# Two adaptively modulated transformer layers, each attention then a GELU MLP

A Trainium2 kernel in raw Bass, and a series of changes to it. Each change is traced through the code, then its result is given.

The kernel runs two layers over 8 batches of 256 tokens, each layer an attention phase and then an MLP phase. The attention phase is a software pipeline: in one step `Stages` names batches n, a, b, c and t, which are normalised, projected to queries and keys, given score maxima and values, put through the softmax, and projected out. Every engine has its own program, those of TensorE, ScalarE, VectorE and GpSimd cut into 16 slots per step, and the programs meet only through counting semaphores. TensorE writes the PSUM banks, ScalarE and VectorE empty them, and the DMA queue's program copies the split queries and keys into `stack`, whose two halves alternate by batch parity. Layer 0 forms its scores in token groups and reads its values from `v_group`; layer 1 forms them head by head and reads `v_sb`.

## The inputs

The reference program's inputs, by name, type and shape:

~~~text
x: float32 [8, 256, 288]
cond_1152: float32 [8, 288]
L0_cond_qkv_w: float32 [288, 864]
L0_cond_qkv_b: float32 [864]
L0_cond_proj_w: float32 [288, 288]
L0_cond_proj_b: float32 [288]
L0_cond_fc1_w: float32 [288, 1152]
L0_cond_fc1_b: float32 [1152]
L0_cond_fc2_w: float32 [1152, 288]
L0_cond_fc2_b: float32 [288]
L0_cond_ada_w: float32 [288, 1728]
L0_cond_ada_b: float32 [1728]
L1_cond_g1: float32 [1]
L1_cond_g2: float32 [1]
L1_cond_qkv_w: float32 [864, 288]
L1_cond_qkv_b: float32 [864]
L1_cond_qg: float32 [1]
L1_cond_kg: float32 [1]
L1_cond_proj_w: float32 [288, 288]
L1_cond_proj_b: float32 [288]
L1_cond_fc1_w: float32 [1152, 288]
L1_cond_fc1_b: float32 [1152]
L1_cond_fc2_w: float32 [288, 1152]
L1_cond_fc2_b: float32 [288]
L1_cond_ada_w: float32 [1728, 288]
L1_cond_ada_b: float32 [1728]
~~~

## The kernel

This version passes the check below. Parts that the changes do not touch are left out, as marked.

~~~python
from contextlib import ExitStack
import numpy as np
import concourse.bass as bass
from concourse import mybir
F32 = mybir.dt.float32
F32R = mybir.dt.float32r
U32 = mybir.dt.uint32
I32 = mybir.dt.int32
ALU = mybir.AluOpType
ACT = mybir.ActivationFunctionType
AX = mybir.AxisListType
P = 128
NB = 8
FREE = 2
TOK = 256
NT = TOK // P
D = 288
H = 16
DH = D // H
F = 4 * D
NM = F // P
REM = D - 2 * P
KREM = 3 * REM + 2
BH = 7
BLK = BH * DH
TAILH = H - 2 * BH
TAIL = BLK - TAILH * DH
KSUM = 96
GH = 4
NG = H // GH
SLOTS = 16
TG = TOK // 32
STACK_DMAS = 12
NGT = TOK // TG
MROW = 3 * DH
BIG = 2.0 ** 100
ADA_KIND = 2 * P + 3 * REM
ADA = 4 * ADA_KIND + 2 * D
EPS0 = 1e-6
EPS1 = 1e-12
LN_SET = "natural_log_exp_and_others"
BANK_MAX, BANK_ST, BANK_AV, BANK_A, BANK_C = (0, 1), (2, 3), 4, (5, 6), 7
BANK_F1, BANK_F2 = (0, 1, 2), (3, 4)
def wait(eng, sem, value):
    if isinstance(value, int) and value <= 0:
        return
    eng.wait_ge(sem, value)
def held(eng, value):
    return value if isinstance(value, int) else eng.to_reg(value)
class Batch:
    def __init__(self, layer, pair, offset):
        self.pair, self.par = pair + offset // 2, offset % 2
        self.first = isinstance(self.pair, int) and self.pair == 0 and self.par == 0
        b = self.pair * 2 + self.par
        self.n = b + layer * NB
        self.qa = b + 2 * layer * NB
        self.qm = b + (2 * layer + 1) * NB
        self.layer = layer
        self.b = b
NORM = (1, 1)
Z_T = (8, 5)
SPLIT_H = (12, 9)
QK = ((0, 2), (0, 2))
HEADS_T = (4, 10)
V = (10, 7)
PROJECT = ((0, 2), (9, 13))
PROB_V, GROUP_PACE = (3, 5), (2, 4)
O_COPY, SUMS, RECIP, DIVIDE = 1, 2, 3, 4
def groups_at(layer, st, s, after):
    got = []
    for g in range(NG):
        at = PROB_V[layer] + GROUP_PACE[layer] * g + after
        if at == s and st.has_c:
            got.append((st.c, g))
        if at == s + SLOTS and st.has_t:
            got.append((st.t, g))
    return got
def attention_steps(eng, step):
    for i in (-3, -2, -1, 0):
        step(0, i)
    with eng.Fori(0, 2) as k:
        for i in (1, 2):
            step(k, i)
    for i in (5, 6, 7, 8):
        step(0, i)
def mlp_steps(eng, step):
# ... lines 87 to 91 left out
    for i in (6, 7):
        step(0, i)
def max_heads(s):
    return [h for h in range(H) if 4 + h * 12 // H == s]
class Stages:
    def __init__(self, layer, k, i):
        self.n, self.a, self.b, self.c, self.t = (Batch(layer, k, i + o) for o in (3, 2, 1, 0, -1))
        self.has_n, self.has_a, self.has_b = i + 3 <= 7, 0 <= i + 2 <= 7, 0 <= i + 1 <= 7
        self.has_c, self.has_t = 0 <= i <= 7, i >= 1
def token_group(u, half, c):
    return 16 * half + GH * u + c
def build(nc, A, out):
    with ExitStack() as ctx:
        sb = lambda name, shape, dt=F32: ctx.enter_context(nc.sbuf_tensor(name, shape, dt))
        sem = lambda name: ctx.enter_context(nc.semaphore(name))
# ... lines 107 to 135 left out
        with ExitStack() as at:
            sa = lambda name, shape, dt=F32: at.enter_context(nc.sbuf_tensor(name, shape, dt))
# ... lines 138 to 157 left out
        with ExitStack() as ml:
            sm = lambda name, shape, dt=F32: ml.enter_context(nc.sbuf_tensor(name, shape, dt))
# ... lines 160 to 164 left out
        with ExitStack() as ad:
            sd = lambda name, shape, dt=F32: ad.enter_context(nc.sbuf_tensor(name, shape, dt))
# ... lines 167 to 177 left out
        v_dram = nc.dram_tensor("v_scratch", (2, TOK, D), F32, kind="Internal").ap()
        ps = ctx.enter_context(nc.psum_tensor("ps", [P, 8, 512], F32))
        gates_dram = nc.dram_tensor("gates_scratch", (2, NB, 2, D), F32, kind="Internal").ap()
# ... lines 181 to 224 left out
        def chunk_base(layer, phase):
            return 10 * layer + 4 * phase
        def chunk_end(layer, phase):
            return chunk_base(layer, phase) + (4 if phase == 0 else 6)
# ... lines 229 to 237 left out
        def _(sp):
# ... lines 239 to 246 left out
            def load_gate(B, phase):
                if phase == 0:
                    if isinstance(B.b, int) and B.b < 2:
                        wait(sp, f2g_done, NT * (NB * B.layer - 1 + B.b) if B.layer else 0)
                    else:
                        wait(sp, res_done, (B.n - 1) * NT)
                elif isinstance(B.b, int) and B.b < 2:
                    sp.wait_ge(res_done, NT * (NB * (B.layer + 1) - 1 + B.b))
                else:
# ... lines 256 to 259 left out
            def stack_rows(B, side, free):
                made = held(sp, B.n * 3 + (side + 1))
                if side == 0:
                    wait(sp, st_ps, free)
                sp.wait_ge(qkhi_done, made)
                hi = qk_hi[0:BLK, side, :, :].rearrange("p a t -> p (a t)").bitcast(F32)
                lo = qk_lo[0:BLK, side, :, :].rearrange("p a t -> p (a t)").bitcast(F32)
                for r, part in zip((0, 1, 2) if side == 0 else (0, 2, 1), (hi, hi, lo)):
                    if part is lo:
                        sp.wait_ge(qklo_done, made)
                    to = stack[DH * r:DH * r + DH, B.par, side, 0:2 * BH, :].rearrange("d (h a) t -> d h (a t)", a=2)
                    sp.dma_start(to.bitcast(F32), part).then_inc(stack_in[B.par], 16)
            def stack_tail(B, free):
                made = held(sp, B.n * 3 + 3)
                wait(sp, st_ps, free)
                sp.wait_ge(qkhi_done, made)
                hi = qk_hi[TAIL:BLK, 2, :, :].bitcast(F32)
                lo = qk_lo[TAIL:BLK, 2, :, :].bitcast(F32)
                to = lambda r, side: stack[DH * r:DH * r + DH, B.par, side, 2 * BH:H, :].bitcast(F32)
                sp.dma_start(to(0, 0), hi[:, 0, :]).then_inc(stack_in[B.par], 16)
                sp.dma_start(to(0, 1), hi[:, 1, :]).then_inc(stack_in[B.par], 16)
                sp.dma_start(to(1, 0), hi[:, 0, :]).then_inc(stack_in[B.par], 16)
                sp.dma_start(to(2, 1), hi[:, 1, :]).then_inc(stack_in[B.par], 16)
                sp.wait_ge(qklo_done, made)
                sp.dma_start(to(2, 0), lo[:, 0, :]).then_inc(stack_in[B.par], 16)
                sp.dma_start(to(1, 1), lo[:, 1, :]).then_inc(stack_in[B.par], 16)
            def max_row(B, half):
                sp.wait_ge(negmax_done, B.n * 2 + (half + 1))
                sp.dma_start(stack[KSUM:KSUM + 1, B.par, 0, 8 * half:8 * half + 8, :].bitcast(F32),
                             negmax[:, half, :].bitcast(F32)).then_inc(maxrow_in[half], 16)
            def v_to_dram(B):
                sp.wait_ge(v_done, (B.n + 1) * NT)
                sp.dma_start(v_dram[B.par].rearrange("(t p) d -> p t d", t=NT), v_rows[:, :, :]
                             ).then_inc(vrow_out, 16)
            def v_to_groups(B):
                sp.wait_ge(vrow_out, (B.n + 1) * 16)
                sp.dma_start(v_group[:, B.par, :, 0:DH],
                             v_dram[B.par].rearrange("(j g) (h d) -> h j g d", j=TG, h=H)).then_inc(v_in[B.par], 16)
            def max_row_tok(B):
                sp.wait_ge(negmax_done, B.n * 2 + 2)
                for half in range(2):
                    sp.dma_start(stack[KSUM:KSUM + 1, B.par, 0, 8 * half:8 * half + 8, :].bitcast(F32),
                                 negmax_tok[64 * half:64 * half + 64, :].bitcast(F32)).then_inc(maxrow_in[half], 16)
            def attention(layer):
                def step(k, i):
                    st = Stages(layer, k, i)
                    if layer == 1 and st.has_c:
                        max_row(st.c, 1)
                    if st.has_c:
                        load_gate(st.c, 0)
                    if layer == 1 and st.has_b:
                        max_row(st.b, 0)
                    if st.has_a:
                        if i == -2:
                            sp.wait_ge(zeroed, 6 if layer == 0 else 10)
                        full = H if layer == 0 else 2 * BH
                        stack_rows(st.a, 0, st.c.n * H + full if st.has_c else 0)
                        stack_rows(st.a, 1, 0)
                        stack_tail(st.a, st.c.n * H + H if st.has_c else 0)
                    if layer == 0 and st.has_b:
                        v_to_dram(st.b)
                        max_row_tok(st.b)
                        v_to_groups(st.b)
                attention_steps(sp, step)
            def mlp(layer):
                def step(k, i):
                    if i >= 0:
                        f = Batch(layer, k, i)
                        load_gate(f, 1)
                mlp_steps(sp, step)
            sp.dma_start(c_t[:, :, :], A["c_t"]).then_inc(ada_in, 16)
# ... lines 331 to 358 left out
            for layer in range(2):
                attention(layer)
                sp.wait_ge(av_ps, NG * NB * (layer + 1))
                load_weights(layer, 1)
                sp.wait_ge(x_att, NT * NB * (layer + 1) + FREE)
# ... lines 364 to 447 left out
            def mlp(layer):
                def step(k, i):
                    d, e, f = Batch(layer, k, i + 2), Batch(layer, k, i + 1), Batch(layer, k, i)
                    if i + 2 <= 7:
                        norm_scale(d, 1)
                    if 0 <= i + 1 <= 7:
                        g_low(e, 0)
                    if i + 2 <= 7:
                        h_lo(d, 1)
                    if 0 <= i:
                        add_mlp(f, 0)
                    if 0 <= i + 1 <= 7:
                        g_low(e, 1)
                        g_low(e, 2)
                    if 0 <= i:
                        add_mlp(f, 1)
                mlp_steps(pool, step)
# ... lines 465 to 482 left out
        def _(act):
            def split_hi(layer, phase):
                if phase == 1:
                    act.wait_ge(av_ps, NG * NB * (layer + 1))
                for c, (src, hi, _lo) in enumerate(chunks(layer, phase)):
                    k = chunk_base(layer, phase) + c
                    act.wait_ge(w_in[k % 2], 16 * (k // 2 + 1))
                    act.activation(hi, stage[:, k % 2, 0:src.shape[1]], ACT.Copy).then_inc(w_hi, 1)
            def modulate(B, phase):
                q = q_of(B, phase)
                wait(act, hs_rem, q)
                wait(act, hs_lo, q)
                for blk in range(3):
                    rows = P if blk < 2 else 3 * REM
                    act.wait_ge(zt_ps, q * 2 + (1 if blk < 2 else 2))
                    src = ps[0:rows, BANK_A[0], blk * TOK:(blk + 1) * TOK] if blk < 2 else ps[0:rows, BANK_A[1], 0:TOK]
                    act.activation(y[0:rows, blk, :], src, ACT.Identity,
                                   bias=mod[0:rows, B.layer, 2 * phase, blk, B.pair, B.par:B.par + 1],
                                   scale=mod[0:rows, B.layer, 2 * phase + 1, blk, B.pair, B.par:B.par + 1]
                                   ).then_inc(y_done, 1)
            def qk_out(B, t, side):
                act.wait_ge(qk_ps, B.n * 4 + (2 * t + side + 1))
                if t == 0 and side == 0:
                    wait(act, qkt_ps, B.n * 3)
                bank = BANK_A[side]
                act.activation(qk_row[:, t, side * D:(side + 1) * D], ps[:, bank, 0:D], ACT.Copy
                               ).then_inc(row_done, 1)
            def squares(B, t):
                m = B.n - NB
                act.wait_ge(row_done, B.n * 4 + (2 * t + 2))
                wait(act, ss_done, m * NT + t)
                act.activation(sq[:, :], qk_row[:, t, :], ACT.Square).then_inc(sq_done, 1)
            def heads_out(B, unit):
                act.wait_ge(qkt_ps, B.n * 3 + (unit + 1))
                wait(act, qklo_done, B.n * 3 - 2 + unit if isinstance(B.n, int) else B.n * 3 + (unit - 2))
                rows, bank = BLK, BANK_A[unit % 2]
                if unit < 2:
                    act.activation(qk_y[0:rows, unit, :, :].rearrange("p a t -> p (a t)"), ps[0:rows, bank, :],
                                   ACT.Copy, scale=qk_gain[0:rows, B.layer, unit:unit + 1]).then_inc(qky_done, 1)
                else:
                    act.activation(qk_y[0:rows, 2, 0, :], ps[0:rows, bank, 0:TOK], ACT.Copy,
                                   scale=qk_gain[0:rows, B.layer, 0:1])
                    act.activation(qk_y[0:rows, 2, 1, :], ps[0:rows, bank, TOK:2 * TOK], ACT.Copy,
                                   scale=qk_gain[0:rows, B.layer, 1:2]).then_inc(qky_done, 1)
            def negate_max(B, half):
                act.wait_ge(maxt_ps, (B.n - NB) * 2 + (half + 1))
                wait(act, maxrow_in[half], B.n * 16)
                act.activation(negmax[:, half, :], ps[0:8, BANK_AV, TOK:2 * TOK], ACT.Copy, scale=-1.0
                               ).then_inc(negmax_done, 1)
            def negate_max_tok(B):
                act.wait_ge(max_done, B.n * H + H)
                for half in range(2):
                    wait(act, maxrow_in[half], B.n * 16)
                act.activation(negmax_tok[:, :], mx_tok[:, :], ACT.Copy, scale=-1.0).then_inc(negmax_done, 2)
            def exps_tok(B, e):
                act.wait_ge(st_ps, B.n * H + 2 * e + 2)
                wait(act, av_ps, B.n * NG + (e // 2 - 1))
                act.activation(prob[:, e % 4 * 2:e % 4 * 2 + 2, 0, :],
                               ps[:, BANK_ST[e % 2], :].rearrange("p (a t) -> p a t", a=2), ACT.Exp
                               ).then_inc(exp_done, 2)
            def exps(B, h):
                act.wait_ge(st_ps, B.n * H + (h + 1))
                g = h // GH
                wait(act, av_ps, B.n * NG + (g - 1))
                act.activation(prob[:, h % (2 * GH), :, :].rearrange("p a t -> p (a t)"),
                               ps[:, BANK_ST[h % 2], :], ACT.Exp).then_inc(exp_done, 1)
            def o_copy(B, g):
                act.wait_ge(av_ps, B.n * NG + (g + 1))
                wait(act, oy_done, B.n * NG + (g - 1))
                act.activation(o_sb[:, g % 2, :], ps[:, BANK_AV, 0:TOK], ACT.Copy).then_inc(o_done, 1)
            def reciprocals(B, g):
                act.wait_ge(sum_ps, B.n * NG + (g + 1))
# ... lines 555 to 559 left out
            def attention(layer):
                def step(k, i):
                    st = Stages(layer, k, i)
                    if not (i > 1 and isinstance(k, int)) and i != 2:
                        act.preload_act_table_set(LN_SET)
                    for s in range(SLOTS):
                        if st.has_c and layer == 0 and s < 8:
                            exps_tok(st.c, s)
                        if st.has_c and layer == 1:
                            exps(st.c, s)
                        for g in groups_at(layer, st, s, O_COPY):
# ... lines 571 to 573 left out
                        if st.has_n and s == Z_T[layer] + 1:
                            modulate(st.n, 0)
                        if st.has_a and s - 1 in QK[layer]:
                            t = QK[layer].index(s - 1)
                            qk_out(st.a, t, 0)
                            qk_out(st.a, t, 1)
                        if st.has_a and layer == 1 and s - 2 in QK[layer]:
                            squares(st.a, QK[layer].index(s - 2))
                        if st.has_a and HEADS_T[layer] + 1 <= s < HEADS_T[layer] + 4:
                            heads_out(st.a, s - HEADS_T[layer] - 1)
                        if st.has_b and layer == 0 and s == 12:
                            negate_max_tok(st.b)
                        if layer == 1 and st.has_c and s == 4:
                            negate_max(st.c, 1)
                        if layer == 1 and st.has_b and s == 12:
                            negate_max(st.b, 0)
                attention_steps(act, step)
            def gelus(B, m):
                j = m // 3
                act.wait_ge(f1_ps, B.n * NM + (m + 1))
                if m % 3 == 0:
                    wait(act, glo_done, B.n * 3 + (j - 1))
# ... lines 596 to 598 left out
            def mlp(layer):
                def step(k, i):
                    d, e = Batch(layer, k, i + 2), Batch(layer, k, i + 1)
                    if i == -2:
                        split_hi(layer, 1)
                    if i == -1:
                        act.wait_ge(x_att, NT * NB * (layer + 1) + FREE)
                    if 0 <= i + 1 <= 7:
                        for m in range(5):
                            gelus(e, m)
                    if i + 2 <= 7:
                        modulate(d, 1)
                    if 0 <= i + 1 <= 7:
                        for m in range(5, NM):
                            gelus(e, m)
                mlp_steps(act, step)
# ... lines 615 to 628 left out
        def _(dve):
# ... lines 630 to 667 left out
            def h_hi(B, phase):
                q = q_of(B, phase)
                dve.wait_ge(y_done, (q + 1) * 3)
                if phase == 0:
                    wait(dve, v_ps, B.n * NT - NT if isinstance(B.n, int) else B.n * NT + (-NT))
                dve.tensor_copy(hs[:, B.par, 0:3, :], y[:, :, :]).then_inc(hs_hi, 1)
                dve.wait_ge(hs_hi, q + 1)
                rem = hs[:, B.par, 2, :]
                dve.scalar_tensor_tensor(out=rem, in0=rem.bitcast(F32), scalar=mask_x[:, 0:1], in1=y[:, 2, :],
                                         op0=ALU.mult, op1=ALU.add).then_inc(hs_rem, 1)
            def v_out(B, t):
                dve.wait_ge(v_ps, B.n * NT + (t + 1))
                wait(dve, av_ps, B.n * NG - NG if isinstance(B.n, int) else B.n * NG + (-NG))
                if B.layer == 0:
                    wait(dve, vrow_out, B.n * 16)
                    dve.tensor_copy(v_rows[:, t, :], ps[:, BANK_A[t], 0:D]).then_inc(v_done, 1)
                    return
                dve.tensor_copy(v_sb[:, B.par, t, :, 0:DH],
                                ps[:, BANK_A[t], 0:D].rearrange("p (h d) -> p h d", h=H)).then_inc(v_done, 1)
            def head_sums(B, t):
                m = B.n - NB
                dve.wait_ge(sq_done, m * NT + (t + 1))
                if t == 0:
                    wait(dve, norm_done, m * NT)
                for side in range(2):
                    dve.tensor_reduce(ss[:, t, side * H:side * H + 2 * BH].rearrange("p (b h) -> p b h", b=2),
                                      sq[:, side * D:side * D + 2 * BLK].rearrange("p (b d h) -> p b h d", b=2, d=DH),
                                      AX.X, ALU.add)
                    last = dve.tensor_reduce(ss[:, t, side * H + 2 * BH:(side + 1) * H],
                                             sq[:, side * D + 2 * BLK:(side + 1) * D].rearrange("p (d h) -> p h d", d=DH),
                                             AX.X, ALU.add)
                last.then_inc(ss_done, 1)
            def rsqrt_heads(B):
                m = B.n - NB
                dve.wait_ge(ss_done, (m + 1) * NT)
                chain = [0]
                def link(ins):
                    chain[0] += 1
                    ins.then_inc(rs_chain, 1)
                    dve.wait_ge(rs_chain, m * 12 + chain[0])
                link(dve.tensor_scalar(ss[:, :, :], ss[:, :, :], EPS1 * EPS1, None, ALU.max))
                link(dve.tensor_scalar(rt[:, :, :].bitcast(U32), ss[:, :, :].bitcast(U32), 1, None,
                                       ALU.logical_shift_right))
                link(dve.tensor_scalar(rs[:, :, :].bitcast(I32), rt[:, :, :].bitcast(I32), -1.0, float(0x5F3759DF),
                                       ALU.mult, ALU.add))
                for _ in range(3):
                    link(dve.tensor_tensor(rt[:, :, :], rs[:, :, :], ss[:, :, :], ALU.mult))
                    link(dve.scalar_tensor_tensor(out=rt[:, :, :], in0=rt[:, :, :], scalar=-0.5, in1=rs[:, :, :],
                                                  op0=ALU.mult, op1=ALU.mult))
                    link(dve.scalar_tensor_tensor(out=rs[:, :, :], in0=rt[:, :, :], scalar=1.5, in1=rs[:, :, :],
                                                  op0=ALU.add, op1=ALU.mult))
            def qk_high(B, unit):
                rows = BLK
                dve.wait_ge(qky_done, B.n * 3 + (unit + 1))
                if unit == 0:
                    first = isinstance(B.n, int) and B.n == 0
                    if not first:
                        other = 1 - B.par
                        dve.wait_ge(stack_in[other], stack_count(B, -1))
                dve.tensor_copy(qk_hi[0:rows, unit, :, :], qk_y[0:rows, unit, :, :]).then_inc(qkhi_done, 1)
            def head_max(B, h):
                dve.wait_ge(max_ps, B.n * H + (h + 1))
                if h == 0:
                    wait(dve, maxt_ps, (B.n - NB) * 2)
                dve.tensor_reduce(mx[:, :, h], ps[:, BANK_MAX[h % 2], :].rearrange("p (a t) -> p a t", a=NT),
                                  AX.X, ALU.max).then_inc(max_done, 1)
            def group_max(B, e):
                dve.wait_ge(max_ps, B.n * H + 2 * e + 2)
                if e == 0:
                    wait(dve, negmax_done, B.n * 2)
                g = token_group(e // 2, e % 2, 0)
                dve.tensor_reduce(mx_tok[:, g:g + GH], ps[:, BANK_MAX[e % 2], :].rearrange("p (a t) -> p a t", a=GH),
                                  AX.X, ALU.max).then_inc(max_done, 2)
            def divide(B, g):
                G = B.n * NG
# ... lines 743 to 746 left out
                if g == 0:
                    wait(dve, proj_ps, B.n * NT - NT if isinstance(B.n, int) else B.n * NT + (-NT))
                dve.tensor_copy(o_hi[:, B.par, g, :], o_y[:, g % 2, :]).then_inc(ohi_done, 1)
            def gated(B, t):
                dve.wait_ge(proj_ps, B.n * NT + (t + 1))
                if t == 0:
                    dve.wait_ge(gate_in[B.par], gate_count(B, 0))
                if B.layer == 1 and isinstance(B.b, int) and B.b == 0:
                    dve.wait_ge(x_mlp, NT * NB)
                dve.wait_ge(x_att, B.n * NT + (t + 1 - NT + FREE))
                dve.tensor_tensor(res[:, t, :], ps[:, BANK_C, 0:D], gate[:, B.par, :], ALU.mult).then_inc(res_done, 1)
            def attention(layer):
                def step(k, i):
                    st = Stages(layer, k, i)
                    for s in range(SLOTS):
# ... lines 762 to 764 left out
                            stats(st.n, 0)
                        if st.has_n and s == NORM[layer] + 2:
                            normalize(st.n, 0)
                        for g in groups_at(layer, st, s, DIVIDE):
                            divide(*g)
                        if st.has_n and s == SPLIT_H[layer]:
                            h_hi(st.n, 0)
                        if st.has_t and s - 1 in PROJECT[layer]:
                            gated(st.t, PROJECT[layer].index(s - 1))
                        if st.has_b and s == V[layer] + 1:
                            v_out(st.b, 0)
                            v_out(st.b, 1)
                        if st.has_a and layer == 1 and s - 3 in QK[layer]:
                            head_sums(st.a, QK[layer].index(s - 3))
                        if st.has_a and layer == 1 and s == 6:
                            rsqrt_heads(st.a)
                        if st.has_a and HEADS_T[layer] + 2 <= s < HEADS_T[layer] + 5:
                            qk_high(st.a, s - HEADS_T[layer] - 2)
                        if st.has_b and layer == 0 and 4 <= s < 12:
                            group_max(st.b, s - 4)
                        if st.has_b and layer == 1:
                            for h in max_heads(s):
                                head_max(st.b, h)
                attention_steps(dve, step)
            def g_high(B, j):
                dve.wait_ge(gelu_done, B.n * NM + 3 * (j + 1))
                if j == 0:
                    wait(dve, f2_ps, B.n * NT - NT if isinstance(B.n, int) else B.n * NT + (-NT))
                par = (B.par + j) % 2
                dve.tensor_copy(g_hi[:, B.par, 3 * j:3 * j + 3, :], g_y[:, par, :, :]).then_inc(ghi_done, 1)
            def bias_gate(B, t):
# ... lines 796 to 798 left out
                if t == 0:
                    dve.wait_ge(b2_in, 16 * (B.layer + 1))
                    dve.wait_ge(x_att, NT * NB * (B.layer + 1) + FREE)
                wait(dve, x_mlp, B.n * NT - NT + t + 1 if isinstance(B.n, int) else B.n * NT + (t + 1 - NT))
                dve.tensor_tensor(res[:, t, :], ps[:, BANK_F2[t], 0:D], b2[:, :], ALU.add).then_inc(f2b_done, 1)
                dve.wait_ge(f2b_done, B.n * NT + (t + 1))
                dve.tensor_tensor(res[:, t, :], res[:, t, :], gate[:, B.par, :], ALU.mult).then_inc(f2g_done, 1)
            def mlp(layer):
                def step(k, i):
                    d, e, f = Batch(layer, k, i + 2), Batch(layer, k, i + 1), Batch(layer, k, i)
                    if i + 2 <= 7:
                        stats(d, 1)
                        normalize(d, 1)
                    if i == -2:
                        split_lo(layer, 1)
                    if 0 <= i + 1 <= 7:
                        g_high(e, 0)
                    if i + 2 <= 7:
                        h_hi(d, 1)
                    if 0 <= i + 1 <= 7:
                        g_high(e, 1)
                    if 0 <= i:
                        bias_gate(f, 0)
                    if 0 <= i + 1 <= 7:
                        g_high(e, 2)
                    if 0 <= i:
                        bias_gate(f, 1)
                mlp_steps(dve, step)
            dve.memset(y[:, 2, :], 1.0).then_inc(gain_set, 1)
            dve.memset(qk_gain[:, 0, 0:1], float(DH) ** -0.5)
            dve.memset(qk_gain[:, 0, 1:2], 1.0).then_inc(gain_set, 1)
            dve.wait_ge(const_in, 16 * 7)
            dve.tensor_copy(apart_r[:, :, :], apart[:, :, :]).then_inc(apart_rounded, 1)
            dve.tensor_copy(qk_gain[:, 1, 0:1], gains[:, 2:3])
            dve.tensor_scalar(qk_gain[:, 1, 1:2], gains[:, 3:4], float(DH) ** 0.5, None, ALU.mult).then_inc(gain_set, 1)
            dve.wait_ge(c_chain, 1)
            dve.tensor_scalar(c_e[:, :, :], c_e[:, :, :], 1.0, None, ALU.add).then_inc(c_chain, 1)
# ... lines 836 to 864 left out
            for layer in range(2):
# ... lines 866 to 868 left out
                dve.memset(v_sb[:, :, :, :, DH + 1:32].rearrange("p a t h e -> p (a t h) e"), 0.0)
                dve.memset(v_sb[:, :, :, :, DH:DH + 1].rearrange("p a t h e -> p (a t h) e"), 1.0).then_inc(v_ones, 1)
                if layer == 0:
                    dve.wait_ge(x_first, 16)
# ... lines 873 to 875 left out
        def _(pe):
# ... lines 877 to 895 left out
            def qk(B, t, part):
# ... lines 897 to 901 left out
                if t == 1:
                    pe.wait_ge(row_done, n * 4 + (part + 1))
                rows_product(BANK_A[part], B, t, wqkv, slice(part * D, (part + 1) * D)).then_inc(qk_ps, 1)
            def v_product(B, t):
                rows_product(BANK_A[t], B, t, wqkv, slice(2 * D, 3 * D)).then_inc(v_ps, 1)
            def heads_transpose(B, unit):
                n = B.n
# ... lines 909 to 925 left out
                ins.then_inc(qkt_ps, 1)
            def max_scores(B, h):
                if h == 0:
                    pe.wait_ge(stack_in[B.par], stack_count(B, 0))
                wait(pe, max_done, B.n * H + (h - 1))
                q, k = stack[0:KSUM, B.par, 0, h, :], stack[0:KSUM, B.par, 1, h, :]
                for t in range(NT):
                    ins = pe.matmul(ps[:, BANK_MAX[h % 2], t * TOK:(t + 1) * TOK], q[:, t * P:(t + 1) * P], k,
                                    start=True, stop=True)
                ins.then_inc(max_ps, 1)
            def max_scores_tok(B, e):
                if e == 0:
                    pe.wait_ge(stack_in[B.par], stack_count(B, 0))
                wait(pe, max_done, B.n * H + 2 * e - 2)
                for c in range(GH):
                    g = token_group(e // 2, e % 2, c)
                    ins = pe.matmul(ps[:, BANK_MAX[e % 2], c * P:(c + 1) * P], by_group(KSUM, B.par, 0, g),
                                    by_group(KSUM, B.par, 1, g), start=True, stop=True)
                ins.then_inc(max_ps, 2)
            def scores_tok(B, e):
                if e == 0:
                    for half in range(2):
                        pe.wait_ge(maxrow_in[half], B.n * 16 + 16)
                wait(pe, exp_done, B.n * H + 2 * e - 2)
                for c in range(GH):
                    g = token_group(e // 2, e % 2, c)
                    ins = pe.matmul(ps[:, BANK_ST[e % 2], c * P:(c + 1) * P], by_group(KSUM + 1, B.par, 1, g),
                                    by_group(KSUM + 1, B.par, 0, g), start=True, stop=True)
                ins.then_inc(st_ps, 2)
            def prob_v_tok(B, u):
                pe.wait_ge(exp_done, B.n * H + GH * (u + 1))
                wait(pe, o_done, B.n * NG + u)
                if u == 0:
                    pe.wait_ge(v_in[B.par], 16 * B.pair + 16)
                for half in range(2):
                    e = 2 * u + half
                    p4 = prob[:, e % 4 * 2:e % 4 * 2 + 2, 0, :]
                    for c in range(GH):
                        ins = pe.matmul(ps[32 * c:32 * c + 32, BANK_AV, half:TOK:2],
                                        v_group[:, B.par, token_group(u, half, c), :],
                                        p4[:, c // 2, c % 2 * P:(c % 2 + 1) * P], start=True, stop=True)
                ins.then_inc(av_ps, 1)
            def transpose_max(B, half):
                pe.wait_ge(max_done, B.n * H + 8 * (half + 1))
                wait(pe, negmax_done, B.n * 2 + half)
                for t in range(NT):
                    ins = pe.transpose(ps[0:8, BANK_AV, TOK + t * P:TOK + (t + 1) * P], mx[:, t, 8 * half:8 * half + 8], ident[:, :])
                ins.then_inc(maxt_ps, 1)
            def scores(B, h):
                if h % 8 == 0:
                    pe.wait_ge(maxrow_in[h // 8], B.n * 16 + 16)
                wait(pe, exp_done, B.n * H + (h - 1))
                q, k = stack[0:KSUM + 1, B.par, 0, h, :], stack[0:KSUM + 1, B.par, 1, h, :]
                for t in range(NT):
                    ins = pe.matmul(ps[:, BANK_ST[h % 2], t * TOK:(t + 1) * TOK], k[:, t * P:(t + 1) * P], q,
                                    start=True, stop=True)
                ins.then_inc(st_ps, 1)
            def prob_v(B, g):
                pe.wait_ge(exp_done, B.n * H + GH * (g + 1))
                wait(pe, o_done, B.n * NG + g)
                if g == 0:
                    pe.wait_ge(v_done, B.n * 2 + 2)
                for t in range(NT):
                    for j in range(GH):
                        h = GH * g + j
                        ins = pe.matmul(ps[32 * j:32 * j + 32, BANK_AV, 0:TOK], v_sb[:, B.par, t, h, :],
                                        prob[:, h % (2 * GH), t, :], start=(t == 0), stop=(t == NT - 1))
                ins.then_inc(av_ps, 1)
            def spread_sums(B, g):
                pe.wait_ge(o_done, B.n * NG + (g + 1))
                pe.matmul(ps[:, BANK_C, 0:TOK], sumsel[:, :], o_sb[:, g % 2, :], start=True, stop=True).then_inc(sum_ps, 1)
            def project(B, t):
                if t == 0:
                    pe.wait_ge(ohi_done, (B.n + 1) * NG)
                    pe.wait_ge(olo_done, (B.n + 1) * NG)
                tok, n = slice(t * P, (t + 1) * P), 0
                for g in range(NG):
                    for o, w in ((o_hi, 0), (o_hi, 1), (o_lo, 0)):
                        ins = pe.matmul(ps[:, BANK_C, 0:D], o[:, B.par, g, tok], wproj[:, w, g, :],
                                        start=(n == 0), stop=(n == 3 * NG - 1))
                        n += 1
                ins.then_inc(proj_ps, 1)
            def attention(layer):
                def step(k, i):
                    st = Stages(layer, k, i)
                    a, b, c, t_ = st.a, st.b, st.c, st.t
                    def free_a(stage):
# ... lines 1013 to 1017 left out
                        elif stage == "v":
                            if st.has_n:
                                pe.wait_ge(y_done, (st.n.qa + 1) * 3)
                            elif st.has_a and layer == 1:
                                pe.wait_ge(row_done, a.n * 4 + 4)
                            elif st.has_a:
                                pe.wait_ge(qky_done, a.n * 3 + 3)
                            else:
                                pe.wait_ge(qky_done, b.n * 3 + 3)
                        elif layer == 1:
                            if st.has_b:
                                pe.wait_ge(v_done, b.n * NT + NT)
                            elif st.has_n:
                                pe.wait_ge(y_done, (st.n.qa + 1) * 3)
                    def free_c(stage, part):
                        if layer == 0:
                            if stage == "project":
                                pe.wait_ge(*((ln_done, (t_.n + 1) * NG) if part == 0 else (res_done, t_.n * NT + 1)))
                            elif part == 0:
                                if st.has_t:
                                    pe.wait_ge(res_done, (t_.n + 1) * NT)
                            else:
                                pe.wait_ge(ln_done, c.n * NG + part)
                        elif stage == "project":
                            if st.has_c:
                                pe.wait_ge(ln_done, c.n * NG + part + 1)
                            else:
                                pe.wait_ge(*((ln_done, (t_.n + 1) * NG) if part == 0 else (res_done, t_.n * NT + 1)))
                        elif part == 0:
                            wait(pe, ln_done, c.n * NG)
                        elif part == 3:
                            pe.wait_ge(ln_done, t_.n * NG + 3)
                        elif st.has_t:
                            pe.wait_ge(res_done, t_.n * NT + part)
                        else:
                            pe.wait_ge(ln_done, c.n * NG + part)
                    for s in range(SLOTS):
                        if st.has_c and layer == 1:
                            scores(c, s)
                        if st.has_c and layer == 0 and s < 8:
                            scores_tok(c, s)
                        for g in groups_at(layer, st, s, 0):
                            if layer == 1 and g[1] == 0:
                                pe.wait_ge(negmax_done, c.n * 2 + 2)
                            if layer == 1 and g[1] == 2 and st.has_b:
                                pe.wait_ge(negmax_done, b.n * 2 + 1)
                            (prob_v_tok if layer == 0 else prob_v)(*g)
                        for B, g in groups_at(layer, st, s, SUMS):
                            free_c("sums", g)
                            spread_sums(B, g)
                        if st.has_a and s in QK[layer]:
                            t = QK[layer].index(s)
                            qk(a, t, 0)
                            qk(a, t, 1)
                        if st.has_n and s == Z_T[layer]:
                            free_a("z")
                            transpose_z(st.n, 0)
                        if st.has_b and s == V[layer]:
                            free_a("v")
                            v_product(b, 0)
                            v_product(b, 1)
                        if st.has_a and HEADS_T[layer] <= s < HEADS_T[layer] + 3:
                            if s == HEADS_T[layer]:
                                free_a("heads")
                            heads_transpose(a, s - HEADS_T[layer])
                        if st.has_t and s in PROJECT[layer]:
                            t = PROJECT[layer].index(s)
                            free_c("project", t)
                            project(t_, t)
                        if st.has_b and layer == 0 and 4 <= s < 12:
                            max_scores_tok(b, s - 4)
                        if st.has_b and layer == 1:
                            for h in max_heads(s):
                                max_scores(b, h)
                        if layer == 1 and st.has_c and s == 3:
                            wait(pe, o_done, c.n * NG)
                            transpose_max(c, 1)
                        if layer == 1 and st.has_b and s == 11:
                            if st.has_c:
                                pe.wait_ge(o_done, c.n * NG + 2)
                            transpose_max(b, 0)
                attention_steps(pe, step)
            def fc1(B, m):
                if m == 0:
                    pe.wait_ge(hs_rem, B.qm + 1)
                    pe.wait_ge(hs_lo, B.qm + 1)
                wait(pe, gelu_done, B.n * NM + (m - 2))
                cols = slice(m * P, (m + 1) * P)
                passes = [(0, 0, P), (1, 1, P), (0, 3, P), (1, 4, P), (3, 0, P), (4, 1, P), (2, 2, KREM)]
                for n, (a, b, rows) in enumerate(passes):
                    ins = pe.matmul(ps[:, BANK_F1[m % 3], 0:TOK], w1[0:rows, b, cols], hs[0:rows, B.par, a, :],
                                    start=(n == 0), stop=(n == len(passes) - 1))
                ins.then_inc(f1_ps, 1)
            def fc2(B, t):
                if t == 0:
                    pe.wait_ge(ghi_done, B.n * 3 + 3)
                    pe.wait_ge(glo_done, B.n * 3 + 3)
                wait(pe, f2b_done, B.n * NT - NT + t + 1 if isinstance(B.n, int) else B.n * NT + (t + 1 - NT))
                tok, n = slice(t * P, (t + 1) * P), 0
                for m in range(NM):
# ... lines 1118 to 1122 left out
            def mlp(layer):
                def step(k, i):
                    d, e, f = Batch(layer, k, i + 2), Batch(layer, k, i + 1), Batch(layer, k, i)
                    if i == -1:
                        pe.wait_ge(w_lo, chunk_end(layer, 1))
                    if 0 <= i + 1 <= 7:
                        for m in range(5):
                            fc1(e, m)
                    if i + 2 <= 7:
                        transpose_z(d, 1)
                    if 0 <= i:
                        fc2(f, 0)
                    if 0 <= i + 1 <= 7:
                        for m in range(5, NM):
                            fc1(e, m)
                    if 0 <= i:
                        fc2(f, 1)
                mlp_steps(pe, step)
# ... lines 1141 to 1170 left out
def kernel(**inputs):
# ... lines 1172 to 1223 left out
    A = {k: nc.dram_tensor(f"in_{k}", v.shape, F32, kind="ExternalInput").ap() for k, v in ins.items()}
    out = nc.dram_tensor("out", (NB, TOK, D), F32, kind="ExternalOutput").ap()
# ... lines 1226 to 1229 left out
~~~

## The check

Each version is built for the chip and then run in the instruction-level simulator with its race detector on. The run must end, and the outputs must be finite and agree with the reference within bounds. A version can fail by a data race (a PSUM bank conflict among them), a semaphore race, a deadlock, NaN or inf, wrong values, a read of memory that it has not written, or a refusal by the build. The simulator fills memory that was never written with NaN and refuses most reads of bytes that still belong to an earlier tile.

## Change 1, to the kernel above

This one passes the check and is taken as given; a later change starts from it.

~~~diff
--- before.py
+++ after.py
@@ -64,6 +64,7 @@
 HEADS_T = (4, 10)
 V = (10, 7)
 PROJECT = ((0, 2), (9, 13))
+MAX_TOK = 2
 PROB_V, GROUP_PACE = (3, 5), (2, 4)
 O_COPY, SUMS, RECIP, DIVIDE = 1, 2, 3, 4
 def groups_at(layer, st, s, after):
@@ -293,6 +294,7 @@
                              ).then_inc(vrow_out, 16)
             def v_to_groups(B):
                 sp.wait_ge(vrow_out, (B.n + 1) * 16)
+                wait(sp, av_ps, B.n * NG - NG if isinstance(B.n, int) else B.n * NG + (-NG))
                 sp.dma_start(v_group[:, B.par, :, 0:DH],
                              v_dram[B.par].rearrange("(j g) (h d) -> h j g d", j=TG, h=H)).then_inc(v_in[B.par], 16)
             def max_row_tok(B):
@@ -524,6 +526,11 @@
                                    scale=qk_gain[0:rows, B.layer, 0:1])
                     act.activation(qk_y[0:rows, 2, 1, :], ps[0:rows, bank, TOK:2 * TOK], ACT.Copy,
                                    scale=qk_gain[0:rows, B.layer, 1:2]).then_inc(qky_done, 1)
+            def v_out(B, t):
+                act.wait_ge(v_ps, B.n * NT + (t + 1))
+                act.wait_ge(av_ps, B.n * NG + (-NG))
+                act.activation(v_sb[:, B.par, t, :, 0:DH],
+                               ps[:, BANK_A[t], 0:D].rearrange("p (h d) -> p h d", h=H), ACT.Copy).then_inc(v_done, 1)
             def negate_max(B, half):
                 act.wait_ge(maxt_ps, (B.n - NB) * 2 + (half + 1))
                 wait(act, maxrow_in[half], B.n * 16)
@@ -581,7 +588,10 @@
                             squares(st.a, QK[layer].index(s - 2))
                         if st.has_a and HEADS_T[layer] + 1 <= s < HEADS_T[layer] + 4:
                             heads_out(st.a, s - HEADS_T[layer] - 1)
-                        if st.has_b and layer == 0 and s == 12:
+                        if st.has_b and layer == 1 and s == V[layer] + 1:
+                            v_out(st.b, 0)
+                            v_out(st.b, 1)
+                        if st.has_b and layer == 0 and s == MAX_TOK + 8:
                             negate_max_tok(st.b)
                         if layer == 1 and st.has_c and s == 4:
                             negate_max(st.c, 1)
@@ -677,13 +687,8 @@
                                          op0=ALU.mult, op1=ALU.add).then_inc(hs_rem, 1)
             def v_out(B, t):
                 dve.wait_ge(v_ps, B.n * NT + (t + 1))
-                wait(dve, av_ps, B.n * NG - NG if isinstance(B.n, int) else B.n * NG + (-NG))
-                if B.layer == 0:
-                    wait(dve, vrow_out, B.n * 16)
-                    dve.tensor_copy(v_rows[:, t, :], ps[:, BANK_A[t], 0:D]).then_inc(v_done, 1)
-                    return
-                dve.tensor_copy(v_sb[:, B.par, t, :, 0:DH],
-                                ps[:, BANK_A[t], 0:D].rearrange("p (h d) -> p h d", h=H)).then_inc(v_done, 1)
+                wait(dve, vrow_out, B.n * 16)
+                dve.tensor_copy(v_rows[:, t, :], ps[:, BANK_A[t], 0:D]).then_inc(v_done, 1)
             def head_sums(B, t):
                 m = B.n - NB
                 dve.wait_ge(sq_done, m * NT + (t + 1))
@@ -697,13 +702,15 @@
                                              sq[:, side * D + 2 * BLK:(side + 1) * D].rearrange("p (d h) -> p h d", d=DH),
                                              AX.X, ALU.add)
                 last.then_inc(ss_done, 1)
-            def rsqrt_heads(B):
+            def rsqrt_heads(B, between):
                 m = B.n - NB
                 dve.wait_ge(ss_done, (m + 1) * NT)
                 chain = [0]
                 def link(ins):
                     chain[0] += 1
                     ins.then_inc(rs_chain, 1)
+                    if chain[0] % 4 == 0 and between:
+                        head_max(*between.pop(0))
                     dve.wait_ge(rs_chain, m * 12 + chain[0])
                 link(dve.tensor_scalar(ss[:, :, :], ss[:, :, :], EPS1 * EPS1, None, ALU.max))
                 link(dve.tensor_scalar(rt[:, :, :].bitcast(U32), ss[:, :, :].bitcast(U32), 1, None,
@@ -771,18 +778,18 @@
                             h_hi(st.n, 0)
                         if st.has_t and s - 1 in PROJECT[layer]:
                             gated(st.t, PROJECT[layer].index(s - 1))
-                        if st.has_b and s == V[layer] + 1:
+                        if st.has_b and layer == 0 and s == V[layer] + 1:
                             v_out(st.b, 0)
                             v_out(st.b, 1)
                         if st.has_a and layer == 1 and s - 3 in QK[layer]:
                             head_sums(st.a, QK[layer].index(s - 3))
                         if st.has_a and layer == 1 and s == 6:
-                            rsqrt_heads(st.a)
+                            rsqrt_heads(st.a, [(st.b, h) for h in max_heads(6) + max_heads(7)] if st.has_b else [])
                         if st.has_a and HEADS_T[layer] + 2 <= s < HEADS_T[layer] + 5:
                             qk_high(st.a, s - HEADS_T[layer] - 2)
-                        if st.has_b and layer == 0 and 4 <= s < 12:
-                            group_max(st.b, s - 4)
-                        if st.has_b and layer == 1:
+                        if st.has_b and layer == 0 and MAX_TOK <= s < MAX_TOK + 8:
+                            group_max(st.b, s - MAX_TOK)
+                        if st.has_b and layer == 1 and not (st.has_a and s in (6, 7)):
                             for h in max_heads(s):
                                 head_max(st.b, h)
                 attention_steps(dve, step)
@@ -1056,6 +1063,11 @@
                             scores(c, s)
                         if st.has_c and layer == 0 and s < 8:
                             scores_tok(c, s)
+                        if st.has_b and layer == 0 and MAX_TOK <= s < MAX_TOK + 8:
+                            max_scores_tok(b, s - MAX_TOK)
+                        if st.has_b and layer == 1:
+                            for h in max_heads(s):
+                                max_scores(b, h)
                         for g in groups_at(layer, st, s, 0):
                             if layer == 1 and g[1] == 0:
                                 pe.wait_ge(negmax_done, c.n * 2 + 2)
@@ -1084,11 +1096,6 @@
                             t = PROJECT[layer].index(s)
                             free_c("project", t)
                             project(t_, t)
-                        if st.has_b and layer == 0 and 4 <= s < 12:
-                            max_scores_tok(b, s - 4)
-                        if st.has_b and layer == 1:
-                            for h in max_heads(s):
-                                max_scores(b, h)
                         if layer == 1 and st.has_c and s == 3:
                             wait(pe, o_done, c.n * NG)
                             transpose_max(c, 1)
~~~

## Change 2, to the kernel above

~~~diff
--- before.py
+++ after.py
@@ -1089,12 +1089,9 @@
                         if st.has_b and layer == 1:
                             for h in max_heads(s):
                                 max_scores(b, h)
-                        if layer == 1 and st.has_c and s == 3:
-                            wait(pe, o_done, c.n * NG)
+                        if layer == 1 and st.has_c and s == 1:
                             transpose_max(c, 1)
                         if layer == 1 and st.has_b and s == 11:
-                            if st.has_c:
-                                pe.wait_ge(o_done, c.n * NG + 2)
                             transpose_max(b, 0)
                 attention_steps(pe, step)
             def fc1(B, m):
~~~

The change issues `transpose_max(c, 1)` at slot 1 instead of slot 3 and drops the `o_done` waits before both `transpose_max` calls. Two things are to be checked: whether no `prob_v` accumulation in `BANK_AV` is open when `transpose_max` writes that bank, and whether the columns `transpose_max` writes are disjoint from those `o_copy` may still be reading and already released by `negate_max`.

TensorE's slot 1 runs `scores(c, 1)`, then `prob_v(t, 3)`, since 5 + 4 * 3 = 17 = 1 + `SLOTS`, then `transpose_max(c, 1)`. Each `prob_v` issues its start and stop products with no other call's product between, so its groups are closed. The next, `prob_v(c, 0)` in slot 5, begins with start. Slot 11 lies between the `prob_v` calls of slots 9 and 13.

`transpose_max` writes columns `TOK` to 2 * `TOK`, and `o_copy` reads 0 to `TOK`. The columns are disjoint, but the Trainium skill's page "PSUM — Partial Sum Buffer" forbids two engines in one bank and quadrant at once, so order decides. `prob_v(t, 3)` waited for `o_copy(t, 2)`. `o_copy(t, 3)` is in ScalarE's slot 2 behind `exps(c, 2)`, which needs `scores(c, 2)`, issued after the transposes; these complete in program order. In slot 11 `spread_sums(c, 1)` comes first and itself waits for `o_done` at `c.n * NG + 2`.

The `negmax_done` waits, `c.n * 2 + 1` and `b.n * 2`, cover the preceding `negate_max` read, so the columns are released.

Verdict: it passes the check.

Result: the version passed the check.

## Change 3, on top of change 1

This one passes the check and is taken as given; a later change starts from it.

~~~diff
--- before.py
+++ after.py
@@ -317,10 +317,12 @@
                         full = H if layer == 0 else 2 * BH
                         stack_rows(st.a, 0, st.c.n * H + full if st.has_c else 0)
                         stack_rows(st.a, 1, 0)
+                    if layer == 0 and st.has_b:
+                        max_row_tok(st.b)
+                    if st.has_a:
                         stack_tail(st.a, st.c.n * H + H if st.has_c else 0)
                     if layer == 0 and st.has_b:
                         v_to_dram(st.b)
-                        max_row_tok(st.b)
                         v_to_groups(st.b)
                 attention_steps(sp, step)
             def mlp(layer):
~~~

## Change 4, on top of change 2

~~~diff
--- before.py
+++ after.py
@@ -583,7 +583,7 @@
                             heads_out(st.a, s - HEADS_T[layer] - 1)
                         if st.has_b and layer == 0 and s == 12:
                             negate_max_tok(st.b)
-                        if layer == 1 and st.has_c and s == 4:
+                        if layer == 1 and st.has_c and s == 2:
                             negate_max(st.c, 1)
                         if layer == 1 and st.has_b and s == 12:
                             negate_max(st.b, 0)
~~~

The change makes ScalarE run `negate_max(st.c, 1)` at slot 2 instead of slot 4. Two things are to be checked: whether `transpose_max(c, 1)` can raise `maxt_ps` without any ScalarE work that now follows the wait, and whether the `maxrow_in[1]` wait still ensures that the previous batch's DMA has read `negmax[:, 1, :]` before it is overwritten.

The version it starts from issues `transpose_max(c, 1)` at the end of TensorE's slot 1. ScalarE's slot 2 opens with `exps(c, 2)`, which waits for `st_ps` at `c.n * H + 3`, raised by `scores(c, 2)` in TensorE's slot 2, behind the transposes. Transposes are matmuls and complete in program order, so `maxt_ps` already stands at `(c.n - NB) * 2 + 2` when `negate_max(c, 1)` asks. The transposes need `negmax_done` at `c.n * 2 + 1`, from ScalarE's slot 12 a step earlier, and `prob_v(t, 3)` ahead of them needs `o_copy(t, 2)` from slot 14 of that step. No ScalarE work behind the wait is required.

`maxrow_in[1]` gains 16 per batch, so `c.n * 16` includes the DMA that `max_row(t, 1)` issued from `negmax[:, 1, :]`. A DMA's full 16 arrives only once its data has landed, so that read is over. `scores(t, 8)` waited for the same number, `t.n * 16 + 16`, a step earlier. For batch 8, layer 0's eight batches give 128. Afterwards `prob_v(c, 0)` in slot 5 still waits for `negmax_done` at `c.n * 2 + 2` before writing `BANK_AV`.

Verdict: it passes the check.

Result: the version passed the check.

## Change 5, on top of change 3

~~~diff
--- before.py
+++ after.py
@@ -294,7 +294,6 @@
                              ).then_inc(vrow_out, 16)
             def v_to_groups(B):
                 sp.wait_ge(vrow_out, (B.n + 1) * 16)
-                wait(sp, av_ps, B.n * NG - NG if isinstance(B.n, int) else B.n * NG + (-NG))
                 sp.dma_start(v_group[:, B.par, :, 0:DH],
                              v_dram[B.par].rearrange("(j g) (h d) -> h j g d", j=TG, h=H)).then_inc(v_in[B.par], 16)
             def max_row_tok(B):
~~~

The change removes the `av_ps` wait that preceded the DMA from `v_dram` into `v_group` in `v_to_groups`. Two things are to be checked: whether the remaining `vrow_out` and `v_done` waits order that DMA after the last `prob_v_tok` read of the same `v_group[:, B.par]`, and whether that ordering holds for every batch, including the first and last steps of the pipeline.

`v_to_groups(B)` still waits for `vrow_out` at `(B.n + 1) * 16`, the completion of `v_to_dram(B)`. That DMA waited for `v_done` at `(B.n + 1) * NT`, raised by VectorE's `v_out`, which waits for `v_ps` from `v_product(B)` in TensorE's slot `V[0]` = 10. The last reader of `v_group[:, B.par]` is `prob_v_tok` of batch n - 2, in slots 3, 5, 7 and 9 of the preceding step. The Trainium skill's page "TensorE: Matmul & The Clock Gate" states that matmuls start and complete in program order, so `v_ps` rises after those reads. The chain orders the DMA behind them, and `av_ps` at 4n - 4 is implied.

Batches 0 and 1 write halves that no product has read; there the deleted line carried -4 and 0, for which `wait` returns at once. In the loop b is 2k + 2 and 2k + 3, and each step keeps the same slots. Batch 7 is b at i = 6, while `prob_v_tok` of batch 5 ran at i = 5. From i = 7 on `has_b` is false and no such DMA is issued.

Verdict: it passes the check.

Result: the version passed the check.
